# A change to a kernel

A Trainium2 kernel in raw Bass for eight cores. Each change is traced through the code before it is run; then its result is given, and at the end why.

## The inputs

From the reference program:

~~~python
kernel_name = 'mk_sandwich_d1_jaxref_1024_47e4a7'
def setup_inputs(seed: int = 0):
    np.random.seed(seed)
    _w = jnp.asarray
    def _L0_attn_setup():
        import jax, jax.numpy as jnp
        import numpy as np
        DIM = 1024
        HEADS = 16
        DIM_HEAD = 64
        B, S = (4, 2048)
        key = jax.random.key(seed)
        ks = jax.random.split(key, 6)
        sd = 1.0 / np.sqrt(DIM)
        return {'latents': jax.random.normal(ks[0], (B, S, DIM), dtype=jnp.float32), 'ln_gamma': jnp.ones((DIM,), dtype=jnp.float32), 'ln_beta': jnp.zeros((DIM,), dtype=jnp.float32), 'Wq': jax.random.normal(ks[1], (DIM, HEADS * DIM_HEAD), dtype=jnp.float32) * sd, 'Wk': jax.random.normal(ks[2], (DIM, HEADS * DIM_HEAD), dtype=jnp.float32) * sd, 'Wv': jax.random.normal(ks[3], (DIM, HEADS * DIM_HEAD), dtype=jnp.float32) * sd, 'Wo': jax.random.normal(ks[4], (HEADS * DIM_HEAD, DIM), dtype=jnp.float32) * sd}
    _L0_attn_in = _L0_attn_setup()
    def _L0_ffn_setup():
        import jax, jax.numpy as jnp
        import numpy as np
        DIM = 1024
        def _reference_tuple_inner(x, W_r, W_k, W_v, mu_r, mu_k):
            B, T, C = x.shape
            x_prev = jnp.concatenate([jnp.zeros((B, 1, C), x.dtype), x[:, :-1, :]], axis=1)
            xr = mu_r * x + (1.0 - mu_r) * x_prev
            xk = mu_k * x + (1.0 - mu_k) * x_prev
            r = jax.nn.sigmoid(jnp.einsum('btc,dc->btd', xr, W_r))
            k = jnp.einsum('btc,dc->btd', xk, W_k)
            k_act = jnp.square(jax.nn.relu(k))
            out = r * jnp.einsum('btc,dc->btd', k_act, W_v)
            new_state = x[:, -1, :]
            return (out, new_state)
        key = jax.random.key(seed)
        ks = jax.random.split(key, 6)
        B, T, C = (8, 2048, DIM)
        x = jax.random.normal(ks[0], (B, T, C), dtype=jnp.float32)
        s = 1.0 / np.sqrt(C)
        W_r = jax.random.uniform(ks[1], (C, C), jnp.float32, -s, s)
        W_k = jax.random.uniform(ks[2], (C, C), jnp.float32, -s, s)
        W_v = jax.random.uniform(ks[3], (C, C), jnp.float32, -s, s)
        mu_r = jax.random.uniform(ks[4], (C,), jnp.float32)
        mu_k = jax.random.uniform(ks[5], (C,), jnp.float32)
        return {'x': x, 'W_r': W_r, 'W_k': W_k, 'W_v': W_v, 'mu_r': mu_r, 'mu_k': mu_k}
    _L0_ffn_in = _L0_ffn_setup()
    _d = {
        "L0_attn_latents": _L0_attn_in["latents"],
        "L0_attn_ln_gamma": _L0_attn_in["ln_gamma"],
        "L0_attn_ln_beta": _L0_attn_in["ln_beta"],
        "L0_attn_Wq": _L0_attn_in["Wq"],
        "L0_attn_Wk": _L0_attn_in["Wk"],
        "L0_attn_Wv": _L0_attn_in["Wv"],
        "L0_attn_Wo": _L0_attn_in["Wo"],
        "L0_ffn_W_r": _L0_ffn_in["W_r"],
        "L0_ffn_W_k": _L0_ffn_in["W_k"],
        "L0_ffn_W_v": _L0_ffn_in["W_v"],
        "L0_ffn_mu_r": _L0_ffn_in["mu_r"],
        "L0_ffn_mu_k": _L0_ffn_in["mu_k"],
    }
    _x0 = _d["L0_attn_latents"]
    _d["L0_attn_latents"] = jax.random.normal(jax.random.fold_in(jax.random.key(seed), 1), (8, 4096, 1024), dtype=_x0.dtype)
    del _x0
    return _d
~~~

## The kernel

This version passes the check below. Parts that the changes do not touch are left out, as marked.

~~~python
import numpy as np
import concourse.bass as bass
import concourse.mybir as mybir
from concourse.bass_utils import run_bass_kernel_spmd
F32 = mybir.dt.float32
BF16 = mybir.dt.bfloat16
U8 = mybir.dt.uint8
AF = mybir.ActivationFunctionType
ALU = mybir.AluOpType
AX = mybir.AxisListType
EPS = 1e-5
S, D = 4096, 1024
CT = D // 128
NT = S // 128
NCH = S // 512
NP = 8
P1 = 3
P2 = NP - P1
NITEM = NP * 16
NB = NITEM * 8
NU = NITEM * 16
# ... lines 22 to 28 stand in the diff
        return i // 16, i % 16
    j = i - P1 * 16
    return P1 + (j % (2 * P2)) // 2, 2 * (j // (2 * P2)) + j % 2
TAIL_BANKS = 4
LAG_O = 13
def make_groups():
    seq = []
    m = 16
    for p in range(1, P1):
        pend = None
        for ch in range(NCH):
            for is_q in (0, 1):
                seq.append(("kq", p, ch, is_q, m))
                if pend is not None:
                    seq.append(("nrm", pend))
                    pend = None
                if m % 4 == 3:
                    pend = m // 4
                m += 1
# ... lines 48 to 67 stand in the diff
        if c == 0:
            seq += [("gap", 0, n) for n in range(14)]
# ... lines 70 to 80 left out
    groups, slots = [], {}
    for grp in seq:
# ... lines 83 to 91 stand in the diff
        elif kind == "gap":
            parts = (0, 0)
        else:
            parts = ((4, 4), (3, 3, 2))[flip]
# ... lines 96 to 110 left out
GROUPS, SLOTS = make_groups()
REAL = [x for x in GROUPS if x[0] is not None]
KIND_OF = [x[3:] for x in REAL]
G_OF = {x[3:]: x[0] for x in REAL}
TAIL = min(x[0] for x in REAL if x[1] is None)
ENDS = {}
for _x in GROUPS:
    if _x[1] is not None:
        ENDS.setdefault(_x[2], []).append(_x)
ENDS_AT = {x[3:]: x[2] for x in GROUPS if x[1] is not None}
LATE = [x for x in GROUPS if x[1] is None]
def bank_of(g):
    return 7 if g < TAIL else (g - TAIL) % TAIL_BANKS
# ... lines 124 to 149 stand in the diff
    out = []
    if kind == "o":
        t, ec = grp[5:]
# ... lines 153 to 172 left out
        t, ec = grp[5:]
# ... lines 174 to 185 left out
        t, ec = grp[5:]
# ... lines 187 to 193 left out
W_SEQ = []
# ... lines 195 to 206 left out
W_OF, _wn = {}, [0, 0]
for _name, _wc, _buf, _b in W_SEQ:
# ... lines 209 to 215 stand in the diff
    w1_h = nc.dram_tensor("w1", [128, CT * 640], F32, kind="ExternalInput").ap()
    w2a_h = nc.dram_tensor("w2a", [128, CT * 512], F32, kind="ExternalInput").ap()
    w2b_h = nc.dram_tensor("w2b", [128, CT * 1920], F32, kind="ExternalInput").ap()
    wf_h = {n: nc.dram_tensor(n, [128, CT * D], F32, kind="ExternalInput").ap()
# ... lines 220 to 223 left out
    muk_h = nc.dram_tensor("muk", [128, CT], F32, kind="ExternalInput").ap()
    out_h = nc.dram_tensor("out", [S, D], F32, kind="ExternalOutput").ap()
# ... lines 226 to 232 stand in the diff
    def sem(name):
        return nc.alloc_semaphore(name)
    def sems(name, n):
        return [sem(f"{name}{i}") for i in range(n)]
    d_x = sems("d_x", 4)
# ... lines 238 to 240 left out
    d_wb = sem("d_wb")
    d_xt = sem("d_xt")
    d_xs = sems("d_xs", 2)
    d_qs = sems("d_qs", 3)
    d_q = sems("d_q", 3)
# ... lines 246 to 256 stand in the diff
    s_stat = sem("s_stat")
# ... lines 258 to 260 left out
    s_tev = sem("s_tev")
# ... lines 262 to 265 left out
    s_sq = sem("s_sq")
    s_pn = sem("s_pn")
    s_pnr = sem("s_pnr")
    s_rf = sem("s_rf")
    s_prod = sem("s_prod")
    s_root = sem("s_root")
    s_bias = sem("s_bias")
    s_sct = sem("s_sct")
    s_exp = sem("s_exp")
    s_vs = sem("s_vs")
    s_oev = sem("s_oev")
    s_att = sem("s_att")
    s_fmm = sem("s_fmm")
    s_fev = sem("s_fev")
    s_fea = sem("s_fea")
# ... lines 281 to 299 stand in the diff
        return nc.alloc_sbuf_tensor_at(name, [128, cols], dtype, offset=base + offset)
    k1_sb = at("k1_sb", P1 * S, BF16, 0)
# ... lines 302 to 308 left out
    xall_sb = at("xall_sb", NCH * CT * 512, BF16, 49152)
    x_sb = at("x_sb", 4 * D, F32, 114688)
    xa_sb = at("xa_sb", EB * D, BF16, 180224)
    xs_sb = [at("xs0_sb", CT * 512, BF16, 169984), at("xs1_sb", CT * 512, BF16, 161792)]
# ... lines 313 to 315 left out
    rt_sb = at("rt_sb", 4 * D, BF16, 24576)
# ... lines 317 to 323 stand in the diff
    rec_sb = at("rec_sb", 256, F32, o6 + 2048)
    attb_sb = at("attb_sb", 512, BF16, o6 + 3072)
# ... lines 326 to 334 stand in the diff
    qm_sb = at("qm_sb", 32, F32, o6 + 19264)
    rf_sb = at("rf_sb", 80, F32, o6 + 16384)
    gcol = at("gcol", CT, F32, o6 + 16704)
    bcol = at("bcol", CT, F32, o6 + 16736)
    const = at("const", 16, F32, o6 + 19392)
    msk_c, half_c, nhalf_c, ceps2_c = (const[:, 0:4], const[:, 4:9], const[:, 9:10], const[:, 10:11])
# ... lines 341 to 347 stand in the diff
    mv_sb = at("mv_sb", 12, F32, o6 + 19840)
    ve_sb = at("ve_sb", 6, F32, o6 + 19904)
    rs_sb = at("rs_sb", 6, F32, o6 + 19936)
    ps = nc.alloc_psum_tensor("ps", [128, 4096], F32)
# ... lines 352 to 356 left out
    def n_dma(i, k):
        return 16 * (i // k + 1)
    def bank(g, n=512):
        return ps[:, 512 * bank_of(g):512 * bank_of(g) + n]
    def x_chunk(ch, c, n0=0, n=512):
        o = (ch * CT + c) * 512 + n0
        return xall_sb[:, o:o + n]
    def k_at(p, c0, n):
        if p < P1:
            return k1_sb[:, p * S + c0:p * S + c0 + n]
        return k2_sb[:, (p - P1) * S + c0:(p - P1) * S + c0 + n]
# ... lines 368 to 373 left out
    def q_index(p, ch):
        return p * NCH + ch if p < P1 else P1 * NCH + P2 * ch + p - P1
# ... lines 376 to 396 stand in the diff
        if n >= 3:
            e.wait_ge(d_qs[n % 3], n_dma(n - 3, 3))
            e.wait_ge(s_sq, m_of_q(n - 3) + 1)
    def run_sync(e):
        for i in range(NT):
            if i >= 4:
# ... lines 403 to 412 stand in the diff
            if n >= 3:
# ... lines 414 to 417 left out
        def attn_store(i):
            p, q = item_of(i)
# ... lines 420 to 435 stand in the diff
                e.wait_ge(d_at[s], 16 * n // 2)
            if c == 0:
                e.wait_ge(s_vs, ATT_END)
            else:
                e.wait_ge(s_fmm, G_OF[("o", c - 1, 3, 1)] + 1)
            e.dma_start(out=at3_sb[:].rearrange("p (c t) -> p c t", t=512),
                        in_=attn_hbm[:, c * 512:(c + 1) * 512].rearrange("(c p) t -> p c t", p=128)
                        ).then_inc(d_at3, 16)
# ... lines 444 to 450 stand in the diff
            e.dma_start(out=wf_sb[buf][:], in_=wf_hbm[name]).then_inc(d_wl[buf], 16)
        def transposes(c):
# ... lines 453 to 459 stand in the diff
                e.dma_start_transpose(out=xnT_sb[:, k * 528 + 16:k * 528 + 528],
# ... lines 461 to 478 stand in the diff
            if b % 16 == 2 and b >= 18 and b // 16 + 2 < NITEM // 2:
# ... lines 480 to 489 left out
        rest = [n for n in range(len(W_SEQ)) if n in w_at.get(NB + 1, ())]
        attn_store(NITEM - 1)
        at3_load(NCH - 1)
        for n in rest:
# ... lines 494 to 501 stand in the diff
        def rstd(i):
# ... lines 503 to 506 left out
            e.activation(sc, mv_sb[:, 2 * (i % 4) + 1:2 * (i % 4) + 2], AF.Ln, scale=1.0 + EPS,
                         bias=ceps2_c)
            e.drain()
            e.activation(sc, sc, AF.Exp, scale=-0.5).then_inc(s_rstd, 1)
# ... lines 511 to 531 left out
        for ch in range(NCH + 2):
            for t in range(4):
# ... lines 534 to 538 left out
                if ch >= 2:
                    if t < 2:
                        key_or_query(ch - 2, t)
# ... lines 542 to 570 stand in the diff
                n = T_OF[("o", c, t)]
                if ec == 0:
                    wait_t_free(e, n)
# ... lines 574 to 584 stand in the diff
                e.wait_ge(s_fmm, g + 1)
                e.activation(k1r_sb[:, (i % 2) * 512:(i % 2 + 1) * 512], bank(g),
                             AF.Relu).then_inc(s_fea, 1)
    def run_vector(e):
# ... lines 589 to 601 left out
        for i in range(NT + 1):
# ... lines 603 to 610 left out
            if i >= 1:
# ... lines 612 to 615 left out
                e.tensor_scalar(xa_sb[:, (k % EB) * D:(k % EB + 1) * D],
                                x_sb[:, (k % 4) * D:(k % 4 + 1) * D],
                                mv_sb[:, 2 * (k % 4):2 * (k % 4) + 1], rs_sb[:, k % 4:k % 4 + 1],
                                ALU.subtract, ALU.mult).then_inc(s_xa, 1)
# ... lines 620 to 642 stand in the diff
        e.wait_ge(s_pn, 5)
# ... lines 644 to 648 left out
        def emptied(grp):
# ... lines 650 to 652 left out
            if kind == "kq":
# ... lines 654 to 663 left out
                e.tensor_copy(dst, bank(g)).then_inc(s_fev, 1)
            elif kind in ("va", "vb"):
                ch, it = rest
                o = (4 * ch + it) * P2 * 128 + (512 if kind == "vb" else 0)
                n = P2 * 128 - 512 if kind == "vb" else 512
                e.wait_ge(s_fmm, g + 1)
                e.tensor_copy(v2_sb[:, o:o + n], bank(g, n)).then_inc(s_fev, 1)
            elif kind == "nrm":
# ... lines 672 to 685 stand in the diff
                i = 8 * c + f
                if i >= 2:
                    e.wait_ge(s_ksq, i - 1)
                e.wait_ge(s_fmm, g + 1)
                e.tensor_scalar_max(k1r_sb[:, (i % 2) * 512:(i % 2 + 1) * 512], bank(g),
                                    0.0).then_inc(s_fev, 1)
            else:
                c, t, ec = rest
                n = T_OF[(kind, c, t)]
# ... lines 695 to 704 stand in the diff
                                           1.0, bank(g), ALU.add, ALU.mult).then_inc(s_fev, 1)
                else:
                    e.tensor_copy(t_half(n, ec), bank(g)).then_inc(s_fev, 1)
        def half_stats(n, ec, i, k, eps, signal):
            e.drain()
            d = ln[i % 2]
            e.bn_stats(d["st"][:, 6 * ec:6 * ec + 6], t_half(n, ec))
            if ec == 1:
                e.drain()
                e.bn_aggr(d["mv"][k], d["st"])
                e.drain()
                e.tensor_scalar_add(d["ve"][k], d["mv"][k][:, 1:2], eps).then_inc(signal, 1)
        def normed(dst, src, i, k):
            d = ln[i % 2]
            return e.tensor_scalar(dst, src, d["mv"][k][:, 0:1], d["rs"][k], ALU.subtract, ALU.mult)
# ... lines 720 to 733 stand in the diff
                half_stats(T_OF[("o", c, k)], ec, i, 0, EPS, s_a3)
# ... lines 735 to 754 stand in the diff
                normed(xn_sb[i % 2][:], x1[:], i, 1).then_inc(s_xn, 1)
            elif stage == "X":
                e.wait_ge(d_tr[k], 16 * (c + 1))
                if c >= 1:
                    e.wait_ge(s_fmm, G_OF[("r", c - 1, 3, 1)] + 1)
                mixed(xr_sb, mur_c, c, k, s_xr)
            elif stage == "Y":
                if c >= 1:
                    e.wait_ge(s_fmm, G_OF[("k", c - 1, 7)] + 1)
                mixed(xk_sb, muk_c, c, k, s_xk)
            elif stage == "Z":
                e.drain()
                e.tensor_copy(xnT3[:, :, 15:16], xnT3[:, :, 527:528]).then_inc(s_mix, 1)
            elif stage == "vs":
                half_stats(T_OF[("v", c, k)], rest[0], i, 2, 4.0 * EPS, s_a5)
# ... lines 770 to 776 stand in the diff
                if i >= 1:
                    e.wait_ge(s_att, i)
                e.tensor_copy(os_sb[:], ps[:, 6 * 512:7 * 512]).then_inc(s_oev, 1)
            elif step == 1:
                e.drain()
                e.tensor_copy(rec_sb[0:64, :], os_sb[64:128, 256:512])
                e.tensor_copy(rec_sb[64:128, :], os_sb[0:64, 256:512])
                e.drain()
                e.tensor_tensor(rec_sb[:], rec_sb[:], os_sb[:, 256:512], ALU.add)
            elif step in (2, 3):
                e.drain()
                h = rec_sb[:, 128 * (step - 2):128 * (step - 1)]
                e.reciprocal(h, h)
            else:
                e.drain()
                if i >= 2:
# ... lines 793 to 815 stand in the diff
        e.wait_ge(s_id, 1)
        def turn(ch, c):
            n = ch * CT + c
            e.wait_ge(s_xa, 4 * (ch + 1))
            if n >= 3:
                e.wait_ge(s_tev, n - 2)
# ... lines 822 to 846 left out
        def norms(dst):
            for j in range(4):
                mm = e.matmul(dst[32 * j:32 * j + 32, :], onesw[:], sq_sb[:, j * 512:(j + 1) * 512],
# ... lines 850 to 856 stand in the diff
            e.wait_ge(s_sq, 4 * n + 4)
            if n:
                e.wait_ge(s_pnr, n)
            norms(ps[:, 3 * 512:4 * 512]).then_inc(s_pn, 1)
        for ch in range(1, NCH + 2):
# ... lines 862 to 875 left out
        def wait_ready(g):
            kind, *rest = KIND_OF[g]
            if g >= TAIL:
                if g - TAIL < TAIL_BANKS:
                    e.wait_ge(s_exp, NU)
                else:
                    wait_emptied(e, g - TAIL_BANKS)
            elif g >= 1:
# ... lines 884 to 892 stand in the diff
                e.wait_ge(s_rf, rest[0] + 1)
            elif kind != "vb":
# ... lines 895 to 903 left out
                else:
                    e.wait_ge(s_ksq, CT * (c + 1))
        def operands(g, c, j):
            kind, *rest = KIND_OF[g]
            if kind == "kq":
                p, ch, is_q, _ = rest
# ... lines 910 to 921 stand in the diff
            if kind == "k":
                o = c * D + rest[1] * 128 + 32 * j
                return w[:, o:o + 32], xk_sb[:, c * 512:(c + 1) * 512], 512
            _, t, ec = rest
# ... lines 926 to 1001 left out
    def run_gpsimd(e):
# ... lines 1003 to 1009 left out
        e.wait_ge(s_one, 1)
# ... lines 1011 to 1026 stand in the diff
        e.wait_ge(s_const, 1)
        for m in range(2 * NCH):
# ... lines 1029 to 1036 left out
                e.dma_start(out=w2a_sb[:], in_=w2a_h).then_inc(d_w2, 16)
        root(0)
# ... lines 1039 to 1066 stand in the diff
            if stage == "os" and rest[0] == 1:
# ... lines 1068 to 1133 stand in the diff
        block.vector(run_vector)
        block.tensor(run_tensor)
        block.gpsimd(run_gpsimd)
    return nc
def _prep_inputs(L0_attn_latents, L0_attn_ln_gamma, L0_attn_ln_beta, L0_attn_Wq,
# ... lines 1139 to 1142 left out
    cols = lambda a, lo, hi: rows(np.asarray(a)[:, lo * 128:hi * 128]).reshape(128, -1)
    pair = lambda a: a.reshape(D, NP, 2, 2, 32).transpose(0, 1, 3, 2, 4).reshape(D, D)
# ... lines 1145 to 1155 stand in the diff
        "wv": f(rows(np.asarray(L0_ffn_W_v).T).reshape(128, -1)),
# ... lines 1157 to 1164 left out
    B = x.shape[0]
# ... lines 1166 to 1169 left out
~~~

## The check

Each version is built for the chip and then run in the instruction-level simulator with its race detector on. The run must end, and the outputs must be finite and agree with the reference within bounds. A version can fail by a data race, a semaphore race, a deadlock, NaN or inf, wrong values, a read of memory that it has not written, or a refusal by the build. The simulator fills memory that was never written with NaN and refuses most reads of bytes that still belong to an earlier tile.

## Change 1, to the kernel above

~~~diff
--- before.py
+++ after.py
@@ -22,7 +22,7 @@
 SC = 3
 EB = 6
 VLAG = 2
-FB = 16
+FB = 6
 ATT_END = 8 * P1 * 16
 def item_of(i):
     if i < P1 * 16:
@@ -48,20 +48,24 @@
         seq.append(("nrm", pend))
         seq.append(("fin", p))
     pend = None
-    for ch in range(NCH):
-        for r in range(2 * P2):
-            seq.append(("kq", P1 + r % P2, ch, int(r >= P2), m))
-            if pend is not None:
+    for is_q in (0, 1):
+        for ch in range(NCH):
+            for r in range(P2):
+                seq.append(("kq", P1 + r, ch, is_q, m))
+                if pend is not None:
+                    seq.append(("nrm", pend))
+                    pend = None
+                if m % 4 == 3:
+                    pend = m // 4
+                m += 1
+            if not is_q:
+                for it in range(4):
+                    seq.append(("va", ch, it))
+                    seq.append(("vb", ch, it))
+            elif ch % 4 == 3:
                 seq.append(("nrm", pend))
+                seq.append(("fin", P1 + ch // 4))
                 pend = None
-            if m % 4 == 3:
-                pend = m // 4
-            m += 1
-        for it in range(4):
-            seq.append(("va", ch, it))
-            seq.append(("vb", ch, it))
-    seq.append(("nrm", pend))
-    seq.append(("fin", P1))
     tiles = [(t, ec) for t in range(4) for ec in range(2)]
     for c in range(NCH):
         seq += [("o", c, t, ec) for t, ec in tiles]
@@ -83,9 +87,7 @@
         kind = grp[0]
         if kind == "o" and grp[2:] == (0, 0):
             b = max(b, ATT_END + 16 * P2 * (grp[1] + 1) + LAG_O)
-        if kind in ("kq", "va"):
-            parts = (4, 4)
-        elif kind == "vb":
+        if kind == "vb":
             parts = (8,)
         elif kind in ("nrm", "fin"):
             parts = (1,)
@@ -124,26 +126,19 @@
 EV_OF = []
 _n = {"d": 0, "a": 0}
 for _x in REAL:
-    _who = "a" if _x[1] is None and _x[3] in ("o", "r", "k") else "d"
+    _who = "a" if _x[3] == "r" or (_x[1] is None and _x[3] in ("o", "k")) else "d"
     _n[_who] += 1
     EV_OF.append((_who, _n[_who]))
-T_OF, X3_OF, T_KIND, X3_KIND, TH_OF = {}, {}, [], [], {}
+T_OF, T_KIND, T_COUNT = {}, [], []
 for _x in REAL:
-    if _x[3] in ("o", "v", "r") and _x[6] == 0:
-        _tile = _x[3:6]
-        if _x[3] == "r":
-            if _x[1] is None:
-                continue
-            TH_OF[_tile[1:]] = len(TH_OF) + 1
-        T_OF[_tile] = len(T_KIND)
-        T_KIND.append(_tile)
-        if _x[3] != "r":
-            X3_OF[_tile] = len(X3_KIND)
-            X3_KIND.append(_tile)
+    if _x[3] in ("o", "v") and _x[6] == 0:
+        T_OF[_x[3:6]] = len(T_KIND)
+        T_KIND.append(_x[3:6])
+        T_COUNT.append(sum(k[0] == _x[3] for k in T_KIND[(len(T_KIND) - 1) % 4::4]))
 TH_AT = {}
 for _x in REAL:
-    if _x[3] == "r" and _x[6] == 1 and _x[1] is not None:
-        TH_AT.setdefault(2 * _x[2] + 5, []).append(_x[4:6])
+    if _x[3] == "r" and _x[1] is not None:
+        TH_AT.setdefault(2 * _x[2] + 2, []).append(_x)
 def followups(grp):
     kind = grp[3]
     c = grp[4]
@@ -209,7 +204,51 @@
     _wn[_buf] += 1
     W_OF[(_name, _wc)] = (_buf, _wn[_buf])
 def norm_range(p):
-    return (4 * p, 4 * p + 4, 1) if p < P1 else (4 * P1, 4 * NP, P2)
+    if p < P1:
+        return 4 * p, 4 * p + 4
+    return (4 * P1, 4 * P1 + 15) if p == P1 else (4 * P1 + 15, 4 * NP)
+def bias_range(p):
+    if p < P1:
+        return p, 1
+    return P1 + P2 * (p - P1), P2
+def bias_of(i):
+    pair, q = item_of(i)
+    return pair if pair < P1 or q < 8 else pair + P2
+FIN_ALL = ("fin", P1 + 1)
+PRECAST = {34: "wo", 40: "wr", 46: "wk", 52: "wv"}
+XS_END = [G_OF[("vb", ch, 3)] for ch in range(NCH)]
+XS_END += [next(x[0] for x in REAL if x[3] == "kq" and x[4:7] == (NP - 1, ch, 1)) for ch in range(NCH)]
+COST = {"sq": 0.45, "ksq": 0.45, "os": 1.1, "vs": 1.1, "B": 0.9, "C": 0.8, "C2": 1.4, "D": 0.9,
+        "X": 1.05, "Y": 1.05, "Z": 0.3, "E": 0.9}
+def pieces(grp):
+    kind = grp[3]
+    if kind == "kq":
+        return [("sq", grp[7], grp[0])]
+    out = []
+    if kind == "k":
+        out.append(("ksq", grp[4], grp[5]))
+    for what in followups(grp):
+        out.append(what)
+        if what[0] == "C":
+            out.append(("C2",) + what[1:])
+    return out
+def plan_pieces():
+    plan, queue = [], []
+    for b in range(NB + 8):
+        step = (b - 9) % 8 if b >= 9 else 7
+        room = 1.95 - (0.75, 1.1, 1.05, 1.05, 0.55, 0, 0, 0)[step]
+        for grp in ENDS.get(b, ()):
+            if grp[0] is not None and EV_OF[grp[0]][0] == "d":
+                room -= 0.75
+            queue += pieces(grp)
+        now = []
+        while queue and room >= 0.6 * COST[queue[0][0]]:
+            room -= COST[queue[0][0]]
+            now.append(queue.pop(0))
+        plan.append(now)
+    plan[-1] += queue
+    return plan
+PLAN = plan_pieces()
 def build_nc():
     nc = bass.Bass("TRN2", target_bir_lowering=False)
     x_h = nc.dram_tensor("x", [S, D], F32, kind="ExternalInput").ap()
@@ -226,7 +265,6 @@
     xt_hbm = nc.dram_tensor("xt_h", [NCH * 128, CT * 512], BF16, kind="Internal").ap()
     qt_hbm = nc.dram_tensor("qt_h", [NP * 128, S], BF16, kind="Internal").ap()
     attn_hbm = nc.dram_tensor("attn_h", [D, S], BF16, kind="Internal").ap()
-    x1_hbm = nc.dram_tensor("x1_h", [S, D], F32, kind="Internal").ap()
     xn_hbm = nc.dram_tensor("xn_h", [S, D], BF16, kind="Internal").ap()
     wf_hbm = {n: nc.dram_tensor(n + "_b", [128, CT * D], BF16, kind="Internal").ap()
               for n in ("wo", "wr", "wk", "wv")}
@@ -246,11 +284,11 @@
     d_at = sems("d_at", 2)
     d_at3 = sem("d_at3")
     d_wl = sems("d_wl", 2)
-    d_x3 = sems("d_x3", 2)
-    d_x1w = sems("d_x1w", 2)
+    d_acc = sems("d_acc", 4)
+    d_x1w = sems("d_x1w", 4)
     d_xn = sems("d_xn", 2)
     d_tr = sems("d_tr", CT)
-    d_out = sems("d_out", 2)
+    d_out = sems("d_out", 4)
     s_const = sem("s_const")
     s_one = sem("s_one")
     s_id = sem("s_id")
@@ -281,19 +319,16 @@
     s_a3 = sem("s_a3")
     s_r3 = sem("s_r3")
     s_n3 = sem("s_n3")
-    s_x1 = sem("s_x1")
     s_a4 = sem("s_a4")
     s_r4 = sem("s_r4")
     s_xn = sem("s_xn")
     s_xr = sem("s_xr")
     s_xk = sem("s_xk")
     s_mix = sem("s_mix")
-    s_th = sem("s_th")
     s_ksq = sem("s_ksq")
     s_a5 = sem("s_a5")
     s_r5 = sem("s_r5")
     s_n5 = sem("s_n5")
-    s_res = sem("s_res")
     fence = nc.alloc_sbuf_tensor("fence", [128, 212800], U8)
     base = 16512
     def at(name, cols, dtype, offset):
@@ -317,7 +352,7 @@
     kact_sb = at("kact_sb", CT * 512, BF16, 32768)
     wf_sb = [at("wf0_sb", CT * D, BF16, 131072), at("wf1_sb", CT * D, BF16, 147456)]
     xnT_sb = at("xnT_sb", CT * 528, BF16, 163840)
-    T_sb = [at("T0_sb", D, F32, 172288), at("T1_sb", D, F32, 40960)]
+    T_sb = [at(f"T{i}_sb", D, F32, o) for i, o in enumerate((172288, 40960, 45056, 192512 + 7168))]
     k1r_sb = at("k1r_sb", 2 * 512, BF16, 176384)
     o6 = 192512
     os_sb = at("os_sb", 512, F32, o6)
@@ -326,9 +361,8 @@
     q_sb = at("q_sb", 3 * 512, BF16, o6 + 4096)
     qst_sb = at("qst_sb", 3 * 512, BF16, o6 + 7168)
     sq_sb = at("sq_sb", 4 * 512, BF16, o6 + 10240)
-    x3_sb = [at("x30_sb", D, F32, 45056), at("x31_sb", D, F32, o6 + 7168)]
     xn_sb = [at("xn0_sb", D, BF16, o6 + 11264), at("xn1_sb", D, BF16, o6 + 14336)]
-    tmp_sb = at("tmp_sb", 512, F32, o6 + 16384)
+    tmp_sb = at("tmp_sb", 1024, BF16, o6 + 16384)
     ident_sb = at("ident_sb", 128, BF16, o6 + 18432)
     onesw = at("onesw", 32, BF16, o6 + 18688)
     ones_f = at("ones_f", 128, F32, o6 + 18752)
@@ -341,7 +375,7 @@
     km_sb = at("km_sb", 10, F32, o6 + 19456)
     prod_sb = at("prod_sb", 5, F32, o6 + 19520)
     root_sb = at("root_sb", 5, F32, o6 + 19552)
-    bias_cols = at("bias_cols", NP, F32, o6 + 19584)
+    bias_cols = at("bias_cols", P1 + 2 * P2, F32, o6 + 19968)
     mur_c = [at("mur_c", CT, F32, o6 + 19616), at("mur1_c", CT, F32, o6 + 19648)]
     muk_c = [at("muk_c", CT, F32, o6 + 19680), at("muk1_c", CT, F32, o6 + 19712)]
     st_sb = at("st_sb", 24, F32, o6 + 19744)
@@ -376,21 +410,20 @@
     def m_of_q(n):
         if n < P1 * NCH:
             return 2 * n + 1
-        return 2 * P1 * NCH + 2 * P2 * ((n - P1 * NCH) // P2) + P2 + (n - P1 * NCH) % P2
+        return 2 * P1 * NCH + P2 * NCH + n - P1 * NCH
     def wait_emptied(e, g):
         who, n = EV_OF[g]
         e.wait_ge(s_fea if who == "a" else s_fev, n)
     def wait_t_free(e, n):
-        if n >= 2:
-            kind, c, t = T_KIND[n - 2]
+        if n >= 4:
+            kind, c, t = T_KIND[n - 4]
             if kind == "o":
-                e.wait_ge(s_x1, 4 * c + t + 1)
-            elif kind == "v":
-                e.wait_ge(s_res, 4 * c + t + 1)
+                e.wait_ge(s_xn, 4 * c + t + 1)
+                e.wait_ge(d_x1w[n % 4], 16 * T_COUNT[n - 4])
             else:
-                e.wait_ge(s_th, TH_OF[(c, t)])
+                e.wait_ge(d_out[n % 4], 16 * T_COUNT[n - 4])
     def t_half(n, ec):
-        return T_sb[n % 2][:, 512 * ec:512 * ec + 512]
+        return T_sb[n % 4][:, 512 * ec:512 * ec + 512]
     def qst_at(n):
         return qst_sb[:, (n % 3) * 512:(n % 3 + 1) * 512]
     def wait_qst_free(e, n):
@@ -403,10 +436,6 @@
                 e.wait_ge(s_xa, i - 3)
             e.dma_start(out=x_sb[:, (i % 4) * D:(i % 4 + 1) * D],
                         in_=x_h[i * 128:(i + 1) * 128, :]).then_inc(d_x[i % 4], 16)
-        for ch in range(NCH):
-            e.wait_ge(s_tev, CT * (ch + 1))
-            e.dma_start(out=xt_hbm[ch * 128:(ch + 1) * 128, :],
-                        in_=xall_sb[:, ch * CT * 512:(ch + 1) * CT * 512]).then_inc(d_xt, 16)
         def q_load(n):
             p, q0 = item_of(2 * n)
             e.wait_ge(d_qs[n % 3], n_dma(n, 3))
@@ -420,16 +449,17 @@
             e.wait_ge(s_att, i + 1)
             e.dma_start(out=attn_hbm[p * 128:(p + 1) * 128, q * 256:(q + 1) * 256],
                         in_=attb_sb[:, (i % 2) * 256:(i % 2 + 1) * 256]).then_inc(d_at[i % 2], 16)
-        def xs_load(ch):
-            if ch == 0:
+        def xs_load(n):
+            if n == 0:
                 e.wait_ge(s_pv, NT)
-            elif ch == 1:
+            elif n == 1:
                 e.wait_ge(s_fmm, G_OF[("fin", P1 - 1)] + 1)
             else:
-                e.wait_ge(s_fmm, G_OF[("vb", ch - 2, 3)] + 1)
+                e.wait_ge(s_fmm, XS_END[n - 2] + 1)
             e.wait_ge(d_xt, 16 * NCH)
-            e.dma_start(out=xs_sb[ch % 2][:], in_=xt_hbm[ch * 128:(ch + 1) * 128, :]
-                        ).then_inc(d_xs[ch % 2], 16)
+            ch = n % NCH
+            e.dma_start(out=xs_sb[n % 2][:], in_=xt_hbm[ch * 128:(ch + 1) * 128, :]
+                        ).then_inc(d_xs[n % 2], 16)
         def at3_load(c):
             n = P1 * 16 + 2 * P2 * (c + 1)
             for s in range(2):
@@ -444,7 +474,7 @@
         def weight_load(n):
             name, wc, buf, before = W_SEQ[n]
             if before is None:
-                wait_emptied(e, G_OF[("fin", P1)])
+                e.wait_ge(s_fmm, (XS_END[NCH - 1] if n == 0 else G_OF[FIN_ALL]) + 1)
                 e.wait_ge(d_wb, 64)
             else:
                 e.wait_ge(s_fmm, before + 1)
@@ -453,7 +483,7 @@
             for s in range(2):
                 e.wait_ge(d_xn[s], 32 * (c + 1))
             if c == 0:
-                wait_emptied(e, G_OF[("fin", P1)])
+                wait_emptied(e, G_OF[FIN_ALL])
             else:
                 e.wait_ge(s_mix, c)
             for k in range(CT):
@@ -461,18 +491,22 @@
                                       in_=xn_hbm[c * 512:(c + 1) * 512, k * 128:(k + 1) * 128]
                                       ).then_inc(d_tr[k], 16)
         xs_at = {FB: 0, ENDS_AT[("fin", P1 - 1)] + 1: 1}
-        for ch in range(2, NCH):
-            xs_at[ENDS_AT[("vb", ch - 2, 3)] + 1] = ch
+        for n in range(2, 2 * NCH):
+            xs_at[ENDS_AT[KIND_OF[XS_END[n - 2]]] + 1] = n
         at3_at = {ATT_END + 16 * P2 * (c + 1) + 7: c for c in range(NCH - 1)}
         w_at = {}
         for n, (_, _, _, before) in enumerate(W_SEQ):
-            b = ENDS_AT[("fin", P1)] + 2 + n if before is None else ENDS_AT.get(KIND_OF[before], NB) + 1
+            b = ENDS_AT[FIN_ALL] + 2 + n if before is None else ENDS_AT.get(KIND_OF[before], NB) + 1
             w_at.setdefault(b, []).append(n)
         tr_at = {ENDS_AT[("gap", 0, 2)] + 2: 0}
         for c in range(1, NCH - 1):
             tr_at[ENDS_AT[("k", c - 1, 6)] + 2] = c
         for n in range(3):
             q_load(n)
+        for ch in range(NCH):
+            e.wait_ge(s_tev, CT * (ch + 1))
+            e.dma_start(out=xt_hbm[ch * 128:(ch + 1) * 128, :],
+                        in_=xall_sb[:, ch * CT * 512:(ch + 1) * CT * 512]).then_inc(d_xt, 16)
         for b in range(NB + 1):
             if b % 8 == 6 and b >= 14:
                 attn_store((b - 14) // 8)
@@ -494,8 +528,8 @@
             if W_SEQ[n][0:2] == ("wr", NCH - 1):
                 transposes(NCH - 1)
             weight_load(n)
-        for s in range(2):
-            e.wait_ge(d_out[s], 16 * NT // 2)
+        for s in range(4):
+            e.wait_ge(d_out[s], 16 * max(T_COUNT[n] for n in range(s, len(T_KIND), 4) if T_KIND[n][0] == "v"))
     def run_scalar(e):
         e.wait_ge(s_const, 1)
         e.wait_ge(d_wc, 64)
@@ -542,29 +576,29 @@
                     else:
                         value(ch - 2, 2 * t - 4)
                         value(ch - 2, 2 * t - 3)
-        def tanh_tile(c, t):
-            n = T_OF[("r", c, t)]
-            wait_emptied(e, G_OF[("r", c, t, 1)])
+        def gate(g, c, t, ec):
             if c >= 1:
-                e.wait_ge(s_fmm, G_OF[("v", c - 1, t, 1)] + 1)
-                wait_emptied(e, G_OF[("v", c - 1, t, 1)])
-            e.activation(rt_sb[:, t * D:(t + 1) * D], T_sb[n % 2][:], AF.Tanh,
-                         scale=0.5).then_inc(s_th, 1)
+                wait_emptied(e, G_OF[("v", c - 1, t, ec)])
+            e.wait_ge(s_fmm, g + 1)
+            e.activation(rt_sb[:, t * D + ec * 512:t * D + ec * 512 + 512], bank(g), AF.Tanh,
+                         scale=0.5).then_inc(s_fea, 1)
         for u in range(NU):
-            for c, t in TH_AT.get(u, ()):
-                tanh_tile(c, t)
+            for g, _, _, _, c, t, ec in TH_AT.get(u, ()):
+                gate(g, c, t, ec)
             if u % 256 == 0 and u // 256 <= P1:
                 e.wait_ge(s_bias, u // 256 + 1)
+            elif u == 16 * (P1 * 16 + 4 * 2 * P2):
+                e.wait_ge(s_bias, P1 + 2)
             if u % 2 == 0 and u >= EB:
                 e.wait_ge(s_vs, (u - EB) // 2 + 1)
             e.wait_ge(s_sct, u + 1)
-            pair = item_of(u // 16)[0]
+            k = bias_of(u // 16)
             e.activation(exp_sb[:, (u % EB) * 1024:(u % EB + 1) * 1024],
                          ps[:, (u % SC) * 1024:(u % SC + 1) * 1024], AF.Exp,
-                         bias=bias_cols[:, pair:pair + 1], scale=0.125).then_inc(s_exp, 1)
+                         bias=bias_cols[:, k:k + 1], scale=0.125).then_inc(s_exp, 1)
         for u in range(NU, NU + 16):
-            for c, t in TH_AT.get(u, ()):
-                tanh_tile(c, t)
+            for g, _, _, _, c, t, ec in TH_AT.get(u, ()):
+                gate(g, c, t, ec)
         for g, _, _, kind, c, *rest in LATE:
             if kind == "o":
                 t, ec = rest
@@ -574,11 +608,7 @@
                 e.wait_ge(s_fmm, g + 1)
                 e.activation(t_half(n, ec), bank(g), AF.Copy).then_inc(s_fea, 1)
             elif kind == "r":
-                t, ec = rest
-                wait_emptied(e, G_OF[("v", c - 1, t, ec)])
-                e.wait_ge(s_fmm, g + 1)
-                e.activation(rt_sb[:, t * D + ec * 512:t * D + ec * 512 + 512], bank(g), AF.Tanh,
-                             scale=0.5).then_inc(s_fea, 1)
+                gate(g, c, *rest)
             elif kind == "k":
                 i = 8 * c + rest[0]
                 e.wait_ge(s_ksq, i - 1)
@@ -620,23 +650,26 @@
             if i in (17, 25):
                 norm_column((i - 17) // 8, (i - 17) // 8 + 1).then_inc(s_pnr, 1)
         def fin_parts(p):
-            n0, n1, _ = norm_range(p)
+            n0, n1 = norm_range(p)
             e.drain()
             for j in range(4):
                 op = e.tensor_scalar_mul(rf_sb[:, j:4 * (n1 - n0):4], qm_sb[:, n0:n1], msk_c[:, j:j + 1])
             op.then_inc(s_rf, 1)
         def fin_max(p, src):
-            n0, n1, np_ = norm_range(p)
-            return e.reduce_max(km_sb[:, 0:2 * np_],
-                                src[:, 0:4 * (n1 - n0)].rearrange("p (c r) -> p r c", r=2 * np_),
-                                axis=AX.X)
+            if p < P1:
+                return e.reduce_max(km_sb[:, 0:2], src[:, 0:16].rearrange("p (c r) -> p r c", r=2), axis=AX.X)
+            nk = P2 * NCH if p == P1 else 0
+            if nk:
+                e.reduce_max(km_sb[:, 0:P2], src[:, 0:nk].rearrange("p (c r) -> p r c", r=P2), axis=AX.X)
+            return e.reduce_max(km_sb[:, P2:2 * P2],
+                                src[:, nk:nk + 4 * P2].rearrange("p (c r) -> p r c", r=P2), axis=AX.X)
         def fin_bias(p):
-            np_ = norm_range(p)[2]
+            k, n = bias_range(p)
             e.drain()
-            e.scalar_tensor_tensor(prod_sb[:, 0:np_], km_sb[:, 0:np_], 1.0 / 64.0,
-                                   km_sb[:, np_:2 * np_], ALU.mult, ALU.mult).then_inc(s_prod, 1)
+            e.scalar_tensor_tensor(prod_sb[:, 0:n], km_sb[:, 0:n], 1.0 / 64.0,
+                                   km_sb[:, n:2 * n], ALU.mult, ALU.mult).then_inc(s_prod, 1)
             e.wait_ge(s_root, p + 1)
-            e.tensor_scalar_mul(bias_cols[:, p:p + np_], root_sb[:, 0:np_], -1.0).then_inc(s_bias, 1)
+            e.tensor_scalar_mul(bias_cols[:, k:k + n], root_sb[:, 0:n], -1.0).then_inc(s_bias, 1)
         norm_column(2, 3).then_inc(s_pnr, 1)
         norm_column(3, 4).then_inc(s_pnr, 1)
         fin_parts(0)
@@ -672,14 +705,14 @@
                 n = rest[0]
                 e.wait_ge(s_fmm, g + 1)
                 e.reduce_max(qm_sb[:, n:n + 1], bank(g), axis=AX.X).then_inc(s_fev, 1)
-                for p in range(1, P1 + 1):
+                for p in range(1, P1 + 2):
                     if norm_range(p)[1] == n + 1:
                         fin_parts(p)
             elif kind == "fin":
                 e.wait_ge(s_fmm, g + 1)
                 fin_max(rest[0], bank(g)).then_inc(s_fev, 1)
                 fin_bias(rest[0])
-                if rest[0] == P1:
+                if rest[0] == P1 + 1:
                     e.memset(xnT3[:, :, 15:16], 0.0)
             elif kind == "k":
                 c, f = rest
@@ -695,10 +728,7 @@
                 if ec == 0:
                     wait_t_free(e, n)
                 if kind == "v":
-                    if (c, t) in TH_OF:
-                        e.wait_ge(s_th, TH_OF[(c, t)])
-                    else:
-                        wait_emptied(e, G_OF[("r", c, t, 1)])
+                    wait_emptied(e, G_OF[("r", c, t, ec)])
                 e.wait_ge(s_fmm, g + 1)
                 if kind == "v":
                     e.scalar_tensor_tensor(t_half(n, ec), rt_sb[:, t * D + ec * 512:t * D + ec * 512 + 512],
@@ -720,14 +750,34 @@
         def mixed(dst, mu, c, k, signal):
             x = xnT3[:, k, 16:528]
             xp = xnT3[:, k, 15:527]
+            tmp = tmp_sb[:, (k % 2) * 512:(k % 2 + 1) * 512]
             e.drain()
-            e.tensor_scalar_mul(tmp_sb[:], xp, mu[1][:, k:k + 1])
+            e.tensor_scalar_mul(tmp, xp, mu[1][:, k:k + 1])
             e.drain()
-            e.scalar_tensor_tensor(dst[:, k * 512:(k + 1) * 512], x, mu[0][:, k:k + 1], tmp_sb[:],
+            e.scalar_tensor_tensor(dst[:, k * 512:(k + 1) * 512], x, mu[0][:, k:k + 1], tmp,
                                    ALU.mult, ALU.add).then_inc(signal, 1)
-        def behind(stage, c, k, *rest):
+        def behind(stage, c, k=0, *rest):
             i = 4 * c + k
-            if stage == "os":
+            if stage == "sq":
+                m, g = c, k
+                p, ch, is_q = KIND_OF[g][1:4]
+                src = qst_at(q_index(p, ch)) if is_q else k_at(p, ch * 512, 512)
+                if m >= 2 * NCH + 4:
+                    e.wait_ge(s_fmm, G_OF[("nrm", m // 4 - 1)] + 1)
+                else:
+                    e.wait_ge(s_pn, m // 4)
+                wait_emptied(e, g)
+                e.tensor_tensor(sq_sb[:, (m % 4) * 512:(m % 4 + 1) * 512], src, src,
+                                ALU.mult).then_inc(s_sq, 1)
+            elif stage == "ksq":
+                f = k
+                i = 8 * c + f
+                k1 = k1r_sb[:, (i % 2) * 512:(i % 2 + 1) * 512]
+                if c >= 1:
+                    e.wait_ge(s_fmm, G_OF[("v", c - 1, 3, 1)] + 1)
+                wait_emptied(e, G_OF[("k", c, f)])
+                e.tensor_tensor(kact_sb[:, f * 512:(f + 1) * 512], k1, k1, ALU.mult).then_inc(s_ksq, 1)
+            elif stage == "os":
                 ec = rest[0]
                 g = G_OF[("o", c, k, ec)]
                 wait_emptied(e, g)
@@ -735,20 +785,22 @@
             elif stage == "B":
                 n = T_OF[("o", c, k)]
                 e.wait_ge(s_r3, i + 1)
-                normed(T_sb[n % 2][:], T_sb[n % 2][:], i, 0).then_inc(s_n3, 1)
-            elif stage == "C":
-                x1 = x3_sb[X3_OF[("o", c, k)] % 2]
+                normed(T_sb[n % 4][:], T_sb[n % 4][:], i, 0).then_inc(s_n3, 1)
+            elif stage in ("C", "C2"):
+                n = T_OF[("o", c, k)]
+                x1 = T_sb[n % 4]
                 d = ln[i % 2]
+                half = 0 if stage == "C" else 1
                 e.drain()
-                e.wait_ge(s_x1, i + 1)
-                for half in range(2):
-                    e.bn_stats(d["st"][:, 6 * half:6 * half + 6], x1[:, 512 * half:512 * half + 512])
-                e.drain()
-                e.bn_aggr(d["mv"][1], d["st"])
-                e.drain()
-                e.tensor_scalar_add(d["ve"][1], d["mv"][1][:, 1:2], EPS).then_inc(s_a4, 1)
+                e.wait_ge(d_acc[n % 4], 16 * T_COUNT[n])
+                e.bn_stats(d["st"][:, 6 * half:6 * half + 6], x1[:, 512 * half:512 * half + 512])
+                if half:
+                    e.drain()
+                    e.bn_aggr(d["mv"][1], d["st"])
+                    e.drain()
+                    e.tensor_scalar_add(d["ve"][1], d["mv"][1][:, 1:2], EPS).then_inc(s_a4, 1)
             elif stage == "D":
-                x1 = x3_sb[X3_OF[("o", c, k)] % 2]
+                x1 = T_sb[T_OF[("o", c, k)] % 4]
                 if i >= 2:
                     e.wait_ge(d_xn[i % 2], n_dma(i - 2, 2))
                 e.wait_ge(s_r4, i + 1)
@@ -770,7 +822,7 @@
             else:
                 n = T_OF[("v", c, k)]
                 e.wait_ge(s_r5, i + 1)
-                normed(T_sb[n % 2][:], T_sb[n % 2][:], i, 2).then_inc(s_n5, 1)
+                normed(T_sb[n % 4][:], T_sb[n % 4][:], i, 2).then_inc(s_n5, 1)
         def attention(i, step):
             if step == 0:
                 e.wait_ge(s_vs, 8 * (i + 1))
@@ -793,23 +845,19 @@
                     e.wait_ge(d_at[i % 2], n_dma(i - 2, 2))
                 e.tensor_tensor(attb_sb[:, (i % 2) * 256:(i % 2 + 1) * 256], os_sb[:, 0:256], rec_sb[:],
                                 ALU.mult).then_inc(s_att, 1)
-        for b in range(NB + 6):
+        for b in range(NB + 8):
             step = (b - 9) % 8
-            if b >= 9 and step == 0:
+            if 9 <= b < 9 + 8 * NITEM and step == 0:
                 attention((b - 9) // 8, 0)
             for grp in ENDS.get(b, ()):
                 emptied(grp)
-            if b >= 9 and 1 <= step <= 4:
+            if 9 < b < 9 + 8 * NITEM and 1 <= step <= 4:
                 attention((b - 9) // 8, step)
-            for grp in ENDS.get(b, ()):
-                for what in followups(grp)[:1]:
-                    behind(*what)
-            for grp in ENDS.get(b - 1, ()):
-                for what in followups(grp)[1:]:
-                    behind(*what)
+            for what in PLAN[b]:
+                behind(*what)
         for grp in LATE:
             emptied(grp)
-            for what in followups(grp):
+            for what in pieces(grp):
                 behind(*what)
     def run_tensor(e):
         e.wait_ge(s_const, 1)
@@ -850,7 +898,7 @@
                               start=True, stop=True, tile_position=(0, 32 * j))
             return mm
         def fin(dst, p):
-            n0, n1, _ = norm_range(p)
+            n0, n1 = norm_range(p)
             return e.matmul(dst[:, 0:4 * (n1 - n0)], ones_f[:], rf_sb[:, 0:4 * (n1 - n0)],
                             start=True, stop=True)
         def pre_norms(n):
@@ -884,9 +932,11 @@
                 wait_emptied(e, g - 1)
             if kind == "kq" or kind == "va":
                 e.wait_ge(d_w2, 64)
-                if kind == "va" or rest[0] >= P1:
-                    ch = rest[1] if kind == "kq" else rest[0]
-                    e.wait_ge(d_xs[ch % 2], n_dma(ch, 2))
+                if kind == "va":
+                    e.wait_ge(d_xs[rest[0] % 2], n_dma(rest[0], 2))
+                elif rest[0] >= P1:
+                    n = rest[1] + NCH * rest[2]
+                    e.wait_ge(d_xs[n % 2], n_dma(n, 2))
             elif kind == "nrm":
                 e.wait_ge(s_sq, 4 * rest[0] + 4)
             elif kind == "fin":
@@ -910,12 +960,12 @@
                 if p < P1:
                     o = (2 * (p - 1) + is_q) * D + c * 128 + 32 * j
                     return w2a_sb[:, o:o + 32], x_chunk(ch, c), 512
-                o = (is_q * P2 + p - P1) * D + c * 128 + 32 * j
+                o = is_q * (P2 * D + CT * P2 * 128) + (p - P1) * D + c * 128 + 32 * j
                 return w2b_sb[:, o:o + 32], xs_sb[ch % 2][:, c * 512:(c + 1) * 512], 512
             if kind in ("va", "vb"):
                 ch, it = rest
                 xo = c * 512 + it * 128 + 32 * j
-                o = 2 * P2 * D + c * P2 * 128 + (512 if kind == "vb" else 0)
+                o = P2 * D + c * P2 * 128 + (512 if kind == "vb" else 0)
                 n = P2 * 128 - 512 if kind == "vb" else 512
                 return xs_sb[ch % 2][:, xo:xo + 32], w2b_sb[:, o:o + n], n
             w = wf_sb[W_OF[("w" + kind, rest[0])][0]]
@@ -1011,16 +1061,14 @@
         e.affine_select(ident_sb[:], ident_sb[:], [[-1, 128]], ALU.is_equal, 0.0, base=0,
                         channel_multiplier=1).then_inc(s_id, 1)
         def square(m, src):
-            if m >= 4 and m < 2 * NCH + 4:
+            if m >= 4:
                 e.wait_ge(s_pn, m // 4)
-            elif m >= 4:
-                e.wait_ge(s_fmm, G_OF[("nrm", m // 4 - 1)] + 1)
             e.tensor_tensor(sq_sb[:, (m % 4) * 512:(m % 4 + 1) * 512], src, src, ALU.mult).then_inc(s_sq, 1)
         def q_store(n, p, ch):
             e.dma_start(out=qt_hbm[p * 128:(p + 1) * 128, ch * 512:(ch + 1) * 512],
                         in_=qst_at(n)).then_inc(d_qs[n % 3], 16)
         def root(p):
-            np_ = norm_range(p)[2]
+            np_ = bias_range(p)[1]
             e.wait_ge(s_prod, p + 1)
             e.tensor_tensor(root_sb[:, 0:np_], prod_sb[:, 0:np_], half_c[:, 0:np_],
                             ALU.pow).then_inc(s_root, 1)
@@ -1039,28 +1087,6 @@
         for k in range(3):
             e.dma_start(out=w2b_sb[:, k * 5 * D:(k + 1) * 5 * D],
                         in_=w2b_h[:, k * 5 * D:(k + 1) * 5 * D]).then_inc(d_w2, 16)
-        for n in ("wo", "wr", "wk", "wv"):
-            e.dma_start(out=wf_hbm[n], in_=wf_h[n]).then_inc(d_wb, 16)
-        def x3_load(n):
-            kind, c, t = X3_KIND[n]
-            i = 4 * c + t
-            if n < 2:
-                e.wait_ge(s_vs, ATT_END)
-                wait_emptied(e, G_OF[("fin", P1)])
-            else:
-                k2, c2, t2 = X3_KIND[n - 2]
-                j = 4 * c2 + t2
-                if k2 == "o":
-                    e.wait_ge(s_xn, j + 1)
-                    e.wait_ge(d_x1w[j % 2], n_dma(j, 2))
-                else:
-                    e.wait_ge(d_out[j % 2], n_dma(j, 2))
-            if kind == "o":
-                src = x_h
-            else:
-                src = x1_hbm
-                e.wait_ge(d_x1w[i % 2], n_dma(i, 2))
-            e.dma_start(out=x3_sb[n % 2][:], in_=src[i * 128:(i + 1) * 128, :]).then_inc(d_x3[n % 2], 16)
         def behind(stage, c, k, *rest):
             i = 4 * c + k
             d = ln[i % 2]
@@ -1068,66 +1094,44 @@
                 e.wait_ge(s_a3, i + 1)
                 e.tensor_tensor(d["rs"][0], d["ve"][0], nhalf_c, ALU.pow).then_inc(s_r3, 1)
             elif stage == "B":
-                n = X3_OF[("o", c, k)]
-                e.wait_ge(d_x3[n % 2], n_dma(n, 2))
+                n = T_OF[("o", c, k)]
                 e.wait_ge(s_n3, i + 1)
-                e.tensor_tensor(x3_sb[n % 2][:], T_sb[T_OF[("o", c, k)] % 2][:], x3_sb[n % 2][:],
-                                ALU.add).then_inc(s_x1, 1)
-                e.wait_ge(s_x1, i + 1)
-                e.dma_start(out=x1_hbm[i * 128:(i + 1) * 128, :], in_=x3_sb[n % 2][:]
-                            ).then_inc(d_x1w[i % 2], 16)
+                e.dma_start(out=T_sb[n % 4][:], in_=x_h[i * 128:(i + 1) * 128, :], accum_op=ALU.add
+                            ).then_inc(d_acc[n % 4], 16)
             elif stage == "C":
+                n = T_OF[("o", c, k)]
                 e.wait_ge(s_a4, i + 1)
                 e.tensor_tensor(d["rs"][1], d["ve"][1], nhalf_c, ALU.pow).then_inc(s_r4, 1)
+                e.wait_ge(d_acc[n % 4], 16 * T_COUNT[n])
+                e.dma_start(out=out_h[i * 128:(i + 1) * 128, :], in_=T_sb[n % 4][:]
+                            ).then_inc(d_x1w[n % 4], 16)
             elif stage == "D":
                 e.wait_ge(s_xn, i + 1)
                 e.dma_start(out=xn_hbm[i * 128:(i + 1) * 128, :], in_=xn_sb[i % 2][:]
                             ).then_inc(d_xn[i % 2], 16)
-                return X3_OF[("o", c, k)] + 2
             elif stage == "vs" and rest[0] == 1:
                 e.wait_ge(s_a5, i + 1)
                 e.tensor_tensor(d["rs"][2], d["ve"][2], nhalf_c, ALU.pow).then_inc(s_r5, 1)
             elif stage == "E":
-                n = X3_OF[("v", c, k)]
-                e.wait_ge(d_x3[n % 2], n_dma(n, 2))
+                n, o = T_OF[("v", c, k)], T_OF[("o", c, k)]
+                e.wait_ge(d_x1w[o % 4], 16 * T_COUNT[o])
                 e.wait_ge(s_n5, i + 1)
-                e.tensor_tensor(x3_sb[n % 2][:], T_sb[T_OF[("v", c, k)] % 2][:], x3_sb[n % 2][:],
-                                ALU.add).then_inc(s_res, 1)
-                e.wait_ge(s_res, i + 1)
-                e.dma_start(out=out_h[i * 128:(i + 1) * 128, :], in_=x3_sb[n % 2][:]
-                            ).then_inc(d_out[i % 2], 16)
-                return n + 2
-            return None
-        due = []
+                e.dma_start(out=out_h[i * 128:(i + 1) * 128, :], in_=T_sb[n % 4][:], accum_op=ALU.add
+                            ).then_inc(d_out[n % 4], 16)
         for grp in GROUPS:
             g, _, _, kind, *rest = grp
-            for n in due:
-                x3_load(n)
-            due = []
             if kind == "kq":
                 p, ch, is_q, m = rest
-                wait_emptied(e, g)
                 if is_q:
-                    square(m, qst_at(q_index(p, ch)))
+                    wait_emptied(e, g)
                     q_store(q_index(p, ch), p, ch)
-                else:
-                    square(m, k_at(p, ch * 512, 512))
+                if m in PRECAST:
+                    n = PRECAST[m]
+                    e.dma_start(out=wf_hbm[n], in_=wf_h[n]).then_inc(d_wb, 16)
             elif kind == "fin":
                 root(rest[0])
-                if rest[0] == P1:
-                    due = [0, 1]
-            elif kind == "k":
-                c, f = rest
-                i = 8 * c + f
-                wait_emptied(e, g)
-                if c >= 1:
-                    e.wait_ge(s_fmm, G_OF[("v", c - 1, 3, 1)] + 1)
-                k1 = k1r_sb[:, (i % 2) * 512:(i % 2 + 1) * 512]
-                e.tensor_tensor(kact_sb[:, f * 512:(f + 1) * 512], k1, k1, ALU.mult).then_inc(s_ksq, 1)
             for what in followups(grp):
-                n = behind(*what)
-                if n is not None and n < len(X3_KIND):
-                    due.append(n)
+                behind(*what)
     with nc.Block() as block:
         block.sync(run_sync)
         block.scalar(run_scalar)
@@ -1145,11 +1149,11 @@
     wq, wk, wv = np.asarray(L0_attn_Wq), np.asarray(L0_attn_Wk), pair(np.asarray(L0_attn_Wv))
     wo = pair(np.asarray(L0_attn_Wo).T).T
     w2 = [cols(w, p, p + 1) for p in range(1, P1) for w in (wk, wq)]
-    w3 = [cols(w, p, p + 1) for w in (wk, wq) for p in range(P1, NP)]
+    w3 = [[cols(w, p, p + 1) for p in range(P1, NP)] for w in (wk, wq)]
     com = {
         "w1": f(np.concatenate([cols(wk, 0, 1), cols(wq, 0, 1), cols(wv, 0, P1)], axis=1)),
         "w2a": f(np.concatenate(w2, axis=1)),
-        "w2b": f(np.concatenate(w3 + [cols(wv, P1, NP)], axis=1)),
+        "w2b": f(np.concatenate(w3[0] + [cols(wv, P1, NP)] + w3[1], axis=1)),
         "wo": f(rows(wo).reshape(128, -1)),
         "wr": f(rows(np.asarray(L0_ffn_W_r).T).reshape(128, -1)),
         "wk": f(rows(np.asarray(L0_ffn_W_k).T).reshape(128, -1)),
~~~

### Trace

1. Hunks in order.
- FB 16→6.
- P2 order becomes all k with va/vb, then all q; `fin` splits into P1 and P1+1; kq/va move to the `flip` parts.
- r is emptied by Scalar; T tables lose r; `TH_AT` uses `2*_x[2]+2`.
- New `norm_range`, `bias_range`, `bias_of`, `PRECAST`, `XS_END`, `pieces`, `PLAN`.
- x1_hbm, x3_sb, s_x1, s_th and s_res go; d_acc arrives; d_x1w and d_out become four each.
- T_sb gets four slots, T3 at o6+7168; tmp becomes two bf16 halves; bias_cols has 13 columns at o6+19968.
- Sync: 16 xs loads, xt stores after the first q loads, new weight and transpose waits.
- Scalar: `gate` replaces `tanh_tile`, and an extra s_bias wait appears.
- Vector: two-part fin, `sq` and `ksq` taken from GpSimd, C split, loop driven by `PLAN`.
- Tensor: w2b offsets, d_xs counts. GpSimd: accumulating DMAs. Host: w2b column order.

2. Norm indices. P2 k groups have m=48..87, q groups 88..127. `norm_range(3)` is (12,27), 60 columns: 40 k and 20 q. `norm_range(4)` is (27,32), 20 columns. At q chunk 3 the last m is 107, 107%4=3, so pend=26, as wanted; at chunk 7, m=127 gives 31. rf_sb holds 80 columns. `fin_max(3)` reads k from 0:40 and q from 40:60; `fin_max(4)` reads 0:20 and keeps km[0:5]. These agree.

3. Bias. `bias_range` gives columns 3..7 and 8..12. Items 48..87 have q<8, items 88..127 q≥8, and u=16*88=1408 waits s_bias≥5, the fifth increment. bias_cols ends at o6+20020, that is 212532 below the 212800 fence. rs_sb ends at 19960. No overlap.

4. Weights. Host order is k 0..5119, v 5120..10239, q from 10240. `operands` gives q `P2*D+CT*P2*128`=10240, v 5120. Do early weight loads destroy q weights? wf0 covers 131072..147456, 8192 bf16 elements of w2b if w2b starts at 131072 (its line is left out), so only k and v bytes, read before `XS_END[7]`, vb chunk 7. Later first loads wait for FIN_ALL. Consistent.

5. xs ring. n=0..7 carries k/v, 8..15 carries q; Tensor waits `n=rest[1]+NCH*rest[2]`. A reload waits `XS_END[n-2]`. xt stores follow three q loads, which need only early prelude queries. No cycle is visible there.

6. T ring. `wait_t_free(n)` waits s_xn and d_x1w for an o tile, d_out for a v tile, with T_COUNT counted per slot. B adds x into T on GpSimd, d_acc is waited by C and by the out_h store; E waits d_x1w before accumulating onto out_h, as the Trainium skill's DMA page demands for accumulating DMAs. Accumulation is issued from GpSimd, which that page allows. Gate operands are PSUM to bf16 SBUF on Scalar, legal. Closed for these accesses.

7. T3 overlays qst_sb (o6+7168..10240) and the start of sq_sb. Who waits for the last q stores, n=61..63, before Vector writes T3 at o(0,3,0)? `wait_qst_free` waits only n-3, and `q_load(63)` comes much later. No direct wait is printed. A chain might run through d_acc of o(0,0), issued later on the same queue; but the skill says DMAs through one queue are not ordered in completion. This stays a possible race.

8. Square moved to Vector. The tensor `nrm` still has `e.wait_ge(s_sq, 4 * rest[0] + 4)`. Vector's loop per b runs `emptied(grp)` for `ENDS[b]` first, then `for what in PLAN[b]: behind(*what)`. `emptied(nrm)` does `e.wait_ge(s_fmm, g + 1)`. So if the square for m=4n+3 is not in the plan before the block where nrm n ends, Vector waits for Tensor and Tensor waits for Vector's own later square. Before the change GpSimd did the square, so this dependence did not exist.

9. How close can they be? Inside a run, pend is emitted after the next kq, so two or three blocks pass. At the end of a run it is immediate: `elif ch % 4 == 3: seq.append(("nrm", pend))` follows kq m=107 and m=127 directly; the same holds for m=31 and 47. nrm has parts (1,), one block. The square must therefore fit in the very block where that kq ends.

10. Room in that block: 1.95 − step cost − 0.75, against 0.6*0.45=0.27. Step 0: 0.45, fits. Step 1: 0.10. Step 2: 0.15. Step 3: 0.15. Step 4: 0.65. Steps 5..7: 1.20. So ending at steps 1, 2 or 3 defers the square and locks.

11. Placing the ends. The rule for `flip` and the slot packing are left out; the calculation takes alternation of two and three blocks among kq/va and consecutive blocks from FB=6.
- p=1: 16 kq take 40, three inner nrms 3; m=31 ends at 48, step (48-9)%8=7, fits.
- nrm 49, fin 50, next start 51; m=47 ends at 93, step 4, fits.
- nrm 94, fin 95; P2 starts 96. 40 k and 32 va take 180, 32 vb take 32, nine nrms 9: q starts at 317.
- q chunks 0..3: 20 kq take 50, nrms 21..25 take 5; m=107 ends at 371, step 362%8=2, room 0.15.

12. Follow block 371: `emptied(kq 107)` runs, the square is queued and not taken. At 372 Vector enters `emptied(nrm 26)` and waits for its matmul. Tensor stands at s_sq≥108 while s_sq is 107. The plan would place the square at 373, behind that wait. Neither moves. m=127, ending near 427 (step 2), would meet the same lock. The dependence on unseen `flip` lines keeps this from being certain, but four boundary alignments must all be favourable to escape.

13. Other self-waits. q eviction waits s_sq of n-3, three groups back; k eviction waits s_ksq two groups back; normal room drains these. Gate at u=2b+2 lets the next group find bank 7 empty a block later; Tensor's score lookahead is left out. s_sq has two incrementing engines, but Vector's m=16 waits s_pn≥4, which follows all 16 GpSimd squares. Ordered.

14. Weighing: index arithmetic, weight layout and the T ring hold. The strongest fault is the static plan putting a square behind the nrm eviction that needs it, met at about block 372, before the possible T3 race beyond block 477. Forecast: a deadlock between Vector and Tensor on s_sq and s_fmm, with doubt left by the unprinted packing lines.

Verdict before the run: it deadlocks (chance of passing: 38 in 100).

### Result

The version deadlocked.

~~~text
DeadlockException: Deadlock detected!
simulate(): machine quiescent with 5 timeline(s) still parked — deadlock:
  Core 0: DVE waits for PE, PE waits for DVE.
  Core 0: DVE is stuck at I-8320 (EventSemaphore, just before kernel.py:707): s_fmm (Sem168) is 180 and must be >= 181. PE I-32099 (Matmult, kernel.py:897) would add 1, but comes 4 instructions after I-32095, where PE is stuck; 283 more instructions would add to it.
  Core 0: PE is stuck at I-32095 (EventSemaphore, just before kernel.py:897): s_sq (Sem156) is 107 and must be >= 108. DVE I-8341 (TensorTensor, kernel.py:770) would add 1, but comes 21 instructions after I-8320, where DVE is stuck; 20 more instructions would add to it.
  Core 0: SP is stuck at I-384 (EventSemaphore, just before kernel.py:450): s_att (Sem167) is 45 and must be >= 46. DVE I-8338 (TensorTensor, kernel.py:846) would add 1, but comes 18 instructions after I-8320, where DVE is stuck; 82 more instructions would add to it.
  Core 0: PL is stuck at I-65556 (EventSemaphore, just before kernel.py:1073): s_prod (Sem160) is 3 and must be >= 4. DVE I-8333 (TensorScalarPtr, kernel.py:669) would add 1, but comes 13 instructions after I-8320, where DVE is stuck; 1 more instruction would add to it.
  Core 0: ACT is stuck at I-3120 (EventSemaphore, just before kernel.py:596): s_sct (Sem163) is 746 and must be >= 747. PE I-32104 (Matmult, kernel.py:1015) would add 1, but comes 9 instructions after I-32095, where PE is stuck; 1301 more instructions would add to it.
~~~

## Trying a fix

Steps 8 to 12 found it: DVE at I-8320 is the `nrm` 26 eviction, needing `s_fmm` 181; PE needs `s_sq` 108, whose square, m=107, is DVE's later I-8341. The plan must place a group's last square at once; a front `ksq` gets the same rule.

~~~diff
--- before.py
+++ after.py
@@ -243,5 +243,6 @@
             queue += pieces(grp)
         now = []
-        while queue and room >= 0.6 * COST[queue[0][0]]:
+        while queue and (room >= 0.6 * COST[queue[0][0]] or queue[0][0] == "ksq"
+                         or (queue[0][0] == "sq" and queue[0][1] % 4 == 3)):
             room -= COST[queue[0][0]]
             now.append(queue.pop(0))
~~~

Square 107 now runs in the block that evicts its group, before `nrm` 26; 127 likewise. A forced square waits only for an older `nrm`, so no new cycle is visible. Its predecessor has had a further block with room. Still open are the accumulating DMA chain, the reuse of `qst_sb` by T3 without a direct wait, and backlogs of X, Y and C pieces in the later phase, none of which the run reached. Chance of passing: 57 in 100.

The patched version passed the check.

The run confirms that the plan was the fault; the patched version was not run on a chip. The patch cures it and gives up the budget's freedom to postpone these squares. The `ksq` rule was not tested alone, and both rules reach only the queue's front.

"A forced square waits only for an older `nrm`" is too narrow: it also calls `wait_emptied(e, g)`, the square for m=19 waits for `s_pn` instead of an `nrm`, and a `ksq` may wait for a `v` group. "Has had a further block with room" guesses at left-out packing.

## Why change 1 failed

The rule comes from the code: Vector is one in-order stream that runs `emptied(grp)` for a block and only then `for what in PLAN[b]`, so a postponed square must still precede that stream's wait on the matmul that reads it. Before the change GpSimd squared on its own stream, so Vector's wait held no square back. The Trainium skill calls VectorE strict FIFO, so a chip would hang too (not run).

The trace in hindsight. The forecast before the run was right. Steps 8 to 12 decided it, and the message bears out their order.

Step 13 is too wide: "q eviction waits s_sq of n-3, three groups back". That holds for P2 queries from the fourth on (n at least 27); the first three look back to the queries of pair 2, more than forty squares back, and for p below P1 `2 * n + 1` makes it six squares back.

Step 11 leaned on left-out packing lines and an assumed two-or-three alternation, which the result supports. Step 4's w2b base rested on a left-out line. The m=127 lock of step 12 was never seen alone. Step 9's "two or three blocks pass" is too narrow: after m=67 and m=87 the value groups of the chunk come before the next kq, so more blocks pass there.

Step 7 dismisses the chain through `d_acc` for a wrong reason. The q stores only read `qst_sb`, and within one ring of one DMA engine a later packet's write comes after an earlier packet's read. Whether Vector waits for that `d_acc` before it writes T3 rests on left-out lines. The doubt was not reached in the failing run; the patched version leaves that overlay as it is and drew no race report.

To carry over. When work moves onto an in-order engine under a static budget that may postpone it, check for every consumer group that the postponed instruction still precedes that same engine's wait on the consumer's result, above all where the consumer directly follows its producer.
